# A change to a kernel

A Trainium2 kernel in raw Bass. Each change is traced through the code before it is run; then its result is given, and at the end why.

## The inputs

From the reference program:

~~~python
kernel_name = 'mk_flamingo_gated_d2_seqx_r4_698d0b'
~~~

The reference program's inputs, by name, type and shape:

~~~text
x: float32 [32, 112, 256]
ctx_768: float32 [32, 375, 192]
g_xattn: float32 [2]
g_ffn: float32 [2]
L0_xattn_Wq: float32 [256, 256]
L0_xattn_Wk: float32 [256, 192]
L0_xattn_Wv: float32 [256, 192]
L0_xattn_Wo: float32 [256, 256]
L0_xattn_bo: float32 [256]
L0_ffn_W: float32 [256, 256]
L0_ffn_b: float32 [256]
L0_ffn_lora_down: float32 [4, 100]
L0_ffn_lora_up: float32 [50, 4]
L0_ffn_down_aux: float32 [100, 256]
L0_ffn_up_aux: float32 [256, 50]
L1_xattn_Wq: float32 [256, 256]
L1_xattn_bq: float32 [256]
L1_xattn_Wk: float32 [192, 256]
L1_xattn_bk: float32 [256]
L1_xattn_Wv: float32 [192, 256]
L1_xattn_bv: float32 [256]
L1_ffn_W_qkv: float32 [256, 768]
L1_ffn_b_qkv: float32 [768]
L1_ffn_W_gate: float32 [256, 8]
L1_ffn_b_gate: float32 [8]
L1_ffn_W_experts: float32 [8, 256, 256]
L1_ffn_b_experts: float32 [8, 256]
~~~

## The kernel

This version passes the check below. Parts that the changes do not touch are left out, as marked.

~~~python
import math
from contextlib import ExitStack
import concourse.bass as bass
from concourse import mybir
F32 = mybir.dt.float32
F16 = mybir.dt.float16
U32 = mybir.dt.uint32
ALU = mybir.AluOpType
ACT = mybir.ActivationFunctionType
AX = mybir.AxisListType
P = 128
SX = 16.0
SW = 256.0
SM = 1024.0
SHIFT2 = math.log(16) * 4 * SX ** 2
EPS = 1e-5
DMA = 16
PEEL = 4
class Chain:
    def __init__(self, sem, steps, by=1):
        self.sem, self.steps, self.by = sem, steps.split(), by
    def after(self, step, b):
        return b * (self.by * len(self.steps)) + self.by * (self.steps.index(step) + 1)
def past(b):
    return not (isinstance(b, int) and b < 0)
def flamingo_kernel(nc, x, ctx_T, ctx_n, consts, consts16, k_init, gates, bias_rows, w_lin, lora_downT, down_aux, lora_upT, up_auxT,
                    w_l1v, w_l1qT, w_l1kT, b_l1q, w_qk, w_vg, b_stack, w_exp, b_exp, out):
    NB, LQ, D = x.shape
    _, LKP, NKC, DN = ctx_n.shape
    LK = LKP * NKC
    KD = D // P
    H0, HD0 = 4, D // 4
    H1, HD1 = 16, D // 16
    E = w_exp.shape[2]
    NG = 4
    with ExitStack() as ctx:
        def sb(name, shape, dt=F32):
            return ctx.enter_context(nc.sbuf_tensor(name, shape, dt))
        def pair(name, shape):
            return sb(name + "_hi", shape, F16), sb(name + "_lo", shape, F16)
        def chain(name, steps, by=1):
            return Chain(ctx.enter_context(nc.semaphore(name)), steps, by)
        def sem(name):
            return ctx.enter_context(nc.semaphore(name))
        quad = ctx.enter_context(nc.psum_tensor("quad", [P, 4, 512], F32))
        bankD, bankC, bankB, bankE = (ctx.enter_context(nc.psum_tensor(f"bank{n}", [P, 512], F32)) for n in "DCBE")
# ... lines 47 to 51 left out
        minus_half = cst[0:LQ, P + 3 + E:P + 4 + E]
        c16 = sb("c16", list(consts16.shape), F16)
        ones16 = c16[:, 0:LQ]
        sel2 = c16[:, LQ:5 * LQ].rearrange("p (i k) -> p i k", i=4)
# ... lines 56 to 61 left out
        WQ, WK, WV, WO, WF = range(5)
# ... lines 63 to 66 left out
        luT, uaT = sb("luT", list(lora_upT.shape)), sb("uaT", list(up_auxT.shape))
        RANK, UDIM = lora_upT.shape[0], up_auxT.shape[0]
        t1 = sb("t1", [RANK, D])
        t2 = sb("t2", [UDIM, D])
        l1q, l1k = sb("l1q", [P, KD, D]), sb("l1k", [P, KD, DN])
        l1b = sb("l1b", [P, KD, 2])
        A_hi, A_lo = pair("A", [P, KD, DN])
        NQK, NVG = 2 * D, D + E
        wqk, wvg = sb("wqk", [P, KD, NQK]), sb("wvg", [P, KD, NVG])
        wqk_hi, wqk_lo = pair("wqks", [P, KD, NQK])
        wvg_hi, wvg_lo = pair("wvgs", [P, KD, NVG])
        NST = DN + NQK + NVG
        stack_f = sb("stack_f", [2, NST])
        stack_h = sb("stack_h", [2, NST], F16)
        stack = sb("stack", [P, NST], F16)
        b_A = stack[:, 0:DN]
        b_qk = stack[:, DN:DN + NQK]
        b_vg = stack[:, DN + NQK:NST]
        wex = sb("wex", [P, KD, E, D])
        wex_hi, wex_lo = pair("wexs", [P, KD, E, D])
        bex = sb("bex", [P, D])
        bex16 = sb("bex16", [P, D], F16)
        ctf = sb("ctf", [P, KD, LK])
        kvA, kvB = sb("kvA", [P, 3, LK], F16), sb("kvB", [P, 3, LK], F16)
        kc0 = sb("kc0", [P, 2, LK], F16)
        kcA, kcB, kcm = (sb(n, [P, LK], F16) for n in ("kcA", "kcB", "kcm"))
        ctn = sb("ctn", [LKP, NKC, DN])
        k_hi, k_lo = pair("k", [P, KD, LK])
        v0 = sb("v0", [LKP, NKC, H0, HD0 + 1])
        xin, xg = sb("xin", [LQ, D]), sb("xg", [LQ, D])
        x1, x1g = sb("x1", [LQ, D]), sb("x1g", [LQ, D])
        x2, x2g = sb("x2", [LQ, D]), sb("x2g", [LQ, D])
        x3, acc, xout = sb("x3", [LQ, D]), sb("acc", [LQ, D]), sb("xout", [LQ, D])
        ln_st = [sb(f"ln{n}_st", [LQ, 6]) for n in range(4)]
        ln_mv = [sb(f"ln{n}_mv", [LQ, 2]) for n in range(4)]
        ln_ve = [sb(f"ln{n}_ve", [LQ, 1]) for n in range(4)]
        ln_rs = [sb(f"ln{n}_rs", [LQ, 1]) for n in range(4)]
        xn = [sb(f"xn{n}", [LQ, D]) for n in range(4)]
        xT = [pair(f"xT{n}", [P, KD, LQ]) for n in range(4)]
        q_hi, q_lo = pair("q", [P, KD, LQ])
        mx0, m0h = sb("mx0", [LQ, P]), sb("m0h", [P, LQ], F16)
        p0T = sb("p0T", [LKP, 2, NKC, 2, LQ])
        rec0, o0 = sb("rec0", [LQ, H0]), sb("o0", [LQ, D])
        oT_hi, oT_lo = pair("oT", [P, KD, LQ])
        qp_hi, qp_lo = pair("qp", [P, KD, LQ])
        mx1, m1h = sb("mx1", [LQ, 1]), sb("m1h", [P, LQ], F16)
        p1T = sb("p1T", [LKP, NKC, LQ])
        z = sb("z", [P, KD, LQ])
        rr1, gr1 = sb("rr1", [LQ, 1]), sb("gr1", [LQ, 1])
# ... lines 116 to 120 left out
        pick0, pick1, comb = sb("pick0", [LQ, E]), sb("pick1", [LQ, E]), sb("comb", [LQ, E])
        rsg, cgS, cgb, cT = sb("rsg", [LQ, 1]), sb("cgS", [LQ, E]), sb("cgb", [LQ, P]), sb("cT", [P, LQ], F16)
        mx2, m2h = sb("mx2", [LQ, P]), sb("m2h", [P, LQ], F16)
        p2T = sb("p2T", [LQ, 4, 4, LQ])
        p2_hi, p2_lo = pair("p2", [LQ, 4, 4, P])
        rec2, o2 = sb("rec2", [LQ, H1]), sb("o2", [LQ, D])
        part = sb("part", [LQ, E, D])
        loads = [sem(n) for n in ("consts_loaded", "linear_loaded", "lora_loaded", "layer1_loaded", "ffn1_loaded",
                                  "experts_loaded")]
        prep, prep_pe, prep_act, prep_pool = sem("prep_dve"), sem("prep_pe"), sem("prep_act"), sem("prep_pool")
        ct_in, cn_in, x_in = chain("ct_in", "c", DMA), chain("cn_in", "c", DMA), chain("x_in", "x", DMA)
        copyAB = chain("copyAB", "c", DMA)
        copyBC = chain("copyBC", "c0 a_hi a_lo b m", DMA)
        stored = chain("stored", "c", DMA)
        ctT = [chain(f"ctT{n}", "hi lo") for n in range(2)]
        kps = chain("kps", "ps hi lo")
        vps = chain("vps", "ps copy")
        ln = [chain(f"ln{n}", "stats mean_var var_eps rstd xn") for n in range(4)]
        xTs = [chain(f"xT{n}s", "ps hi lo") for n in range(4)]
# ... lines 140 to 167 left out
        def at(i):
            return [i - s if 0 <= i - s < NB else None for s in range(4)]
        def iterations(eng, body):
            for i in range(PEEL):
                body(*at(i))
            with eng.Fori(PEEL, NB) as i:
                body(i, i - 1, i - 2, i - 3)
            for i in range(NB, NB + 3):
                body(*at(i))
        @block.sync
        def _(sp):
# ... lines 179 to 184 left out
            def load_ctx_T(b):
                if past(b - 1):
                    sp.wait_ge(ctT[0].sem, ctT[0].after("lo", b - 1))
                    sp.wait_ge(ctT[1].sem, ctT[1].after("lo", b - 1))
                sp.dma_start(ctf[:], ctx_T[b]).then_inc(ct_in.sem, DMA)
            def load_ctx_n(c):
                if past(c - 1):
                    sp.wait_ge(zs.sem, zs.after("ps", c - 1))
                sp.dma_start(ctn[:], ctx_n[c]).then_inc(cn_in.sem, DMA)
            def load_x(b):
                if past(b - 1):
                    sp.wait_ge(xg_s.sem, xg_s.after("sum", b - 1))
                    sp.wait_ge(ln[0].sem, ln[0].after("xn", b - 1))
                sp.dma_start(xin[:], x[b]).then_inc(x_in.sem, DMA)
# ... lines 199 to 201 left out
                    sp.wait_ge(st1.sem, st1.after("ps", b - 1))
# ... lines 203 to 207 left out
            def copy_A_to_B(a):
                sp.wait_ge(ctT[0].sem, ctT[0].after("lo", a))
                sp.wait_ge(ctT[1].sem, ctT[1].after("lo", a))
                if past(a - 1):
                    sp.wait_ge(copyBC.sem, copyBC.after("m", a - 1))
                sp.dma_start(kvB[:], kvA[:]).then_inc(copyAB.sem, DMA)
            def store(d):
                sp.wait_ge(fin.sem, fin.after("sum", d))
                sp.dma_start(out[d], xout[:]).then_inc(stored.sem, DMA)
# ... lines 217 to 227 left out
            def body(a, b, c, d, more):
                A, B, C, DD = (v is not None for v in (a, b, c, d))
                if A: load_x(a)
                if C: load_ctx_n(c)
                if A and more: load_ctx_T(a + 1)
                if B: copy_B_to_C(b)
                if A: copy_A_to_B(a)
                if DD: store(d)
# ... lines 236 to 244 left out
        def _(pe):
            mm = pe.matmul
            def group(o, terms):
                for n, (w, m) in enumerate(terms):
                    last = mm(o, w, m, start=(n == 0), stop=(n == len(terms) - 1))
                return last
            def three(wh, wl, mh, ml):
                return [(wh, mh), (wh, ml), (wl, mh)]
# ... lines 253 to 264 left out
            pe.wait_ge(prep, PREP)
            pe.wait_ge(prep_pool, POOL_PREP)
            pe.wait_ge(loads[0], 7 * DMA)
            def kv_terms(w, cols, keys, stationary_w):
                wh, wl = lin_hi[:, w, :, cols], lin_lo[:, w, :, cols]
                xh, xl, xs = kvA[:, 0, keys], kvA[:, 1, keys], kvA[:, 2, keys]
                terms = [(wh[:, 0], xh), (wh[:, 0], xl), (wl[:, 0], xh), (wh[:, 1], xs), (wl[:, 1], xs)]
                return terms if stationary_w else [(m, w) for w, m in terms]
            def project_k(a):
                pe.wait_ge(ctT[0].sem, ctT[0].after("lo", a))
                pe.wait_ge(ctT[1].sem, ctT[1].after("lo", a))
                if past(a - 1):
                    pe.wait_ge(st0[0].sem, st0[0].after("exp", a - 1))
                for m in range(KD):
                    last = group(quad[:, m, 0:LK], kv_terms(WK, slice(m * P, (m + 1) * P), slice(0, LK), True))
                last.then_inc(kps.sem, 1)
            def project_v(a):
                if past(a - 1):
                    pe.wait_ge(st0[1].sem, st0[1].after("exp", a - 1))
                for c in range(NKC):
                    last = group(quad[0:LKP, 2 + c // 2, c % 2 * D:(c % 2 + 1) * D],
                                 kv_terms(WV, slice(0, D), slice(c * LKP, (c + 1) * LKP), False))
                last.then_inc(vps.sem, 1)
            def norm_T(n, b, bank, free, step, fb):
                pe.wait_ge(ln[n].sem, ln[n].after("xn", b))
                if past(fb):
                    pe.wait_ge(free.sem, free.after(step, fb))
                for c in range(KD):
                    last = pe.transpose(bank[:, c * LQ:(c + 1) * LQ], xn[n][:, c * P:(c + 1) * P], ident[0:LQ, 0:LQ])
                last.then_inc(xTs[n].sem, 1)
            def project_q(b):
                pe.wait_ge(xTs[0].sem, xTs[0].after("lo", b))
                h, l = xT[0]
                for m in range(KD):
                    cols = slice(m * P, (m + 1) * P)
                    last = group(bankB[:, m * LQ:(m + 1) * LQ], [t for c in range(KD) for t in three(
                        lin_hi[:, WQ, c, cols], lin_lo[:, WQ, c, cols], h[:, c, :], l[:, c, :])])
                last.then_inc(qs.sem, 1)
            def scores0(b):
                pe.wait_ge(qs.sem, qs.after("hi", b))
                pe.wait_ge(kps.sem, kps.after("lo", b))
                pe.wait_ge(vps.sem, vps.after("copy", b))
                if past(b - 3):
                    pe.wait_ge(cb_s.sem, cb_s.after("sum", b - 3))
# ... lines 309 to 313 left out
            def max0_T(b):
                pe.wait_ge(sh0[0].sem, sh0[0].after("max", b))
                pe.wait_ge(sh0[1].sem, sh0[1].after("max", b))
                pe.wait_ge(qs.sem, qs.after("lo", b))
                pe.transpose(bankB[:, 0:LQ], mx0[:], ident[0:LQ, 0:LQ]).then_inc(mt0.sem, 1)
# ... lines 319 to 331 left out
            def values0(b):
                pe.wait_ge(st0[0].sem, st0[0].after("exp", b))
                pe.wait_ge(st0[1].sem, st0[1].after("exp", b))
                for h in range(H0):
                    last = group(bankB[0:LQ, h * (HD0 + 1):(h + 1) * (HD0 + 1)],
                                 [(p0T[:, h % 2, c, h // 2, :], v0[:, c, h, :]) for c in range(NKC)])
                last.then_inc(pv0.sem, 1)
            def out0_T(b):
                pe.wait_ge(pv0.sem, pv0.after("norm", b))
                for c in range(KD):
                    last = pe.transpose(bankB[:, c * LQ:(c + 1) * LQ], o0[:, c * P:(c + 1) * P], ident[0:LQ, 0:LQ])
                last.then_inc(ot_s.sem, 1)
            def project_o(b):
                pe.wait_ge(ot_s.sem, ot_s.after("lo", b))
                group(bankB[0:LQ, 0:D], [t for c in range(KD) for t in three(
                    oT_hi[:, c, :], oT_lo[:, c, :], lin_hi[:, WO, c, :], lin_lo[:, WO, c, :])]).then_inc(wo_s.sem, 1)
            def ffn0(c_):
                pe.wait_ge(xTs[1].sem, xTs[1].after("lo", c_))
                h, l = xT[1]
                group(bankC[0:LQ, 0:D], [t for c in range(KD) for t in three(
                    h[:, c, :], l[:, c, :], lin_hi[:, WF, c, :], lin_lo[:, WF, c, :])]).then_inc(f0_s.sem, 1)
            def query_keys(c_):
                pe.wait_ge(xTs[2].sem, xTs[2].after("lo", c_))
                h, l = xT[2]
                for m in range(KD):
                    cols = slice(m * P, (m + 1) * P)
                    last = group(bankC[:, m * LQ:(m + 1) * LQ], [t for c in range(KD) for t in three(
                        A_hi[:, c, cols], A_lo[:, c, cols], h[:, c, :], l[:, c, :])] + [(b_A[:, cols], ones16)])
                last.then_inc(qps.sem, 1)
            def scores1(c_):
                pe.wait_ge(qps.sem, qps.after("lo", c_))
                pe.wait_ge(copyBC.sem, copyBC.after("m", c_))
                group(bankC[0:LQ, 0:LK], [(qp_hi[:, 0, :], kc0[:, 0, :]), (qp_hi[:, 1, :], kcA[:])]).then_inc(sh1.sem, 1)
            def max1_T(c_):
                pe.wait_ge(sh1.sem, sh1.after("max", c_))
                pe.transpose(bankC[0:1, 0:LQ], mx1[:], ident[0:LQ, 0:LQ]).then_inc(mt1.sem, 1)
            def scores1_T(c_):
                pe.wait_ge(mt1.sem, mt1.after("copy", c_))
                for c in range(NKC):
                    keys = slice(c * LKP, (c + 1) * LKP)
                    last = group(bankC[0:LKP, c * LQ:(c + 1) * LQ], [
                        (kc0[:, 0, keys], qp_hi[:, 0, :]), (kc0[:, 0, keys], qp_lo[:, 0, :]), (kc0[:, 1, keys], qp_hi[:, 0, :]),
                        (kcA[:, keys], qp_hi[:, 1, :]), (kcB[:, keys], qp_lo[:, 1, :]), (kcm[:, keys], m1h[:])])
                last.then_inc(st1.sem, 1)
            def sums1(c_):
                pe.wait_ge(st1.sem, st1.after("exp", c_))
                pe.wait_ge(cn_in.sem, cn_in.after("c", c_))
                for m in range(KD):
                    last = group(bankC[:, m * LQ:(m + 1) * LQ],
                                 [(ctn[:, c, m * P:(m + 1) * P], p1T[:, c, :]) for c in range(NKC)])
                last.then_inc(zs.sem, 1)
            def out1(c_):
                pe.wait_ge(zs.sem, zs.after("copy", c_))
                group(bankC[0:LQ, 0:D + 1], [(z[:, c, :], wv1[:, c, :]) for c in range(KD)]).then_inc(o1_s.sem, 1)
            def project_qk(d):
                pe.wait_ge(xTs[3].sem, xTs[3].after("lo", d))
                h, l = xT[3]
                for m in range(4):
                    cols = slice(m * P, (m + 1) * P)
                    last = group(bankD[:, m * LQ:(m + 1) * LQ], [t for c in range(KD) for t in three(
                        wqk_hi[:, c, cols], wqk_lo[:, c, cols], h[:, c, :], l[:, c, :])] + [(b_qk[:, cols], ones16)])
                last.then_inc(qk_s.sem, 1)
            def project_vg(d):
                pe.wait_ge(xTs[3].sem, xTs[3].after("lo", d))
                if past(d - 1):
                    pe.wait_ge(moe[NG - 1].sem, moe[NG - 1].after("odd", d - 1))
                h, l = xT[3]
                group(bankE[0:LQ, 0:NVG], [t for c in range(KD) for t in three(
                    h[:, c, :], l[:, c, :], wvg_hi[:, c, :], wvg_lo[:, c, :])] + [(ones16, b_vg)]).then_inc(vg_s.sem, 1)
            def scores2(d, a, b):
                pe.wait_ge(qk_s.sem, qk_s.after("khi", d))
                if a is not None:
                    pe.wait_ge(kps.sem, kps.after("lo", a))
                    pe.wait_ge(vps.sem, vps.after("copy", a))
                elif b is not None:
                    pe.wait_ge(st0[0].sem, st0[0].after("exp", b))
# ... lines 408 to 410 left out
                for i in range(4):
                    for n in range(4):
                        r = slice(32 * n, 32 * n + 32)
                        last = mm(quad[0:LQ, n, i * LQ:(i + 1) * LQ], q2_hi[r, i // 2, i % 2, :], k2_hi[r, i // 2, :],
                                  start=True, stop=True)
                last.then_inc(sh2.sem, 1)
            def max2_T(d):
                pe.wait_ge(sh2.sem, sh2.after("max_b", d))
                pe.wait_ge(qk_s.sem, qk_s.after("klo", d))
                pe.transpose(bankD[:, 0:LQ], mx2[:], ident[0:LQ, 0:LQ]).then_inc(mt2.sem, 1)
            def scores2_T(d):
                pe.wait_ge(mt2.sem, mt2.after("copy", d))
                for c in range(KD):
                    for t in range(3):
                        for n in range(4):
                            r = slice(32 * n, 32 * n + 32)
                            mm(quad[0:LQ, n, c * 2 * LQ:(c + 1) * 2 * LQ], (k2_hi, k2_hi, k2_lo)[t][r, c, :],
                               (q2_hi, q2_lo, q2_hi)[t][r, c].rearrange("p s q -> p (s q)"), start=(t == 0), stop=False)
                    for i in (2 * c, 2 * c + 1):
                        for n in range(4):
                            r = slice(32 * n, 32 * n + 32)
                            last = mm(quad[0:LQ, n, i * LQ:(i + 1) * LQ], sel2[r, i, :], m2h[r, :], start=False,
                                      stop=(i % 2 == 1))
                last.then_inc(st2[0].sem, 1)
            def experts(j, d):
# ... lines 436 to 439 left out
                h, l = xT[3]
                cols = slice(2 * j, 2 * j + 2)
                group(bankE[0:LQ, 0:2 * D], [t for c in range(KD) for t in three(
                    h[:, c, :], l[:, c, :], wex_hi[:, c, cols].rearrange("p e n -> p (e n)"),
                    wex_lo[:, c, cols].rearrange("p e n -> p (e n)"))]).then_inc(moe[j].sem, 1)
            def values2(d):
                pe.wait_ge(st2[0].sem, st2[0].after("lo", d))
                pe.wait_ge(st2[1].sem, st2[1].after("lo", d))
                pe.wait_ge(vg_s.sem, vg_s.after("lo", d))
# ... lines 449 to 453 left out
            def combine_T(d):
                pe.wait_ge(gate_s.sem, gate_s.after("bias", d))
                pe.wait_ge(mt2.sem, mt2.after("copy", d))
                pe.transpose(bankD[:, 0:LQ], cgb[:], ident[0:LQ, 0:LQ]).then_inc(cT_s.sem, 1)
            def expert_bias(d):
                pe.wait_ge(cT_s.sem, cT_s.after("copy", d))
                pe.wait_ge(st2[1].sem, st2[1].after("exp", d))
                mm(quad[0:LQ, 1, 0:D], cT[:], bex16[:], start=True, stop=True).then_inc(cb_s.sem, 1)
            def body(a, b, c, d):
                A, B, C, DD = (v is not None for v in (a, b, c, d))
                if B: norm_T(0, b, bankB, wo_s, "x1", b - 1)
                if C: norm_T(1, c, bankC, o1_s, "x3", c - 1)
                if DD: norm_T(3, d, bankD, cT_s, "copy", d - 1)
                if B: project_q(b)
                if C: ffn0(c)
                if DD: project_qk(d)
                if B: scores0(b)
                if DD: project_vg(d)
                if C: norm_T(2, c, bankC, f0_s, "x2", c)
                if DD: experts(0, d)
                if B: max0_T(b)
                if C: query_keys(c)
                if B: scores0_T(0, b)
                if B: scores0_T(1, b)
                if C: scores1(c)
                if DD: experts(1, d)
                if A: project_k(a)
                if C: max1_T(c)
                if A: project_v(a)
                if C: scores1_T(c)
                if B: values0(b)
                if C: sums1(c)
                if B: out0_T(b)
                if DD: scores2(d, a, b)
                if DD: experts(2, d)
                if DD: max2_T(d)
                if C: out1(c)
                if DD: scores2_T(d)
                if B: project_o(b)
                if DD: experts(3, d)
                if DD: combine_T(d)
                if DD: values2(d)
                if DD: expert_bias(d)
            iterations(pe, body)
        @block.scalar
        def _(act):
            act.wait_ge(loads[0], 7 * DMA)
            act.activation(th[:], gate_in[:], ACT.Tanh).then_inc(prep_act, 1)
            def hi(ch, step, b, dst, src, scale, free, fstep, fb):
                act.wait_ge(ch.sem, ch.after(step, b))
                if past(fb):
                    act.wait_ge(free.sem, free.after(fstep, fb))
                act.activation(dst, src, ACT.Copy, scale=scale).then_inc(ch.sem, 1)
            def cols(bank, k, w, rows=P):
                return bank[0:rows, 0:k * w].rearrange("p (k w) -> p k w", k=k)
            def keys_hi(a):
                hi(kps, "ps", a, k_hi[:], quad[:, 0:2, 0:LK], 1 / SW, st0[1], "ps", a - 1)
            def values_copy(a):
                hi(vps, "ps", a, v0[:].rearrange("p c h e -> p (c h) e")[:, :, 0:HD0],
                   quad[0:LKP, 2:4, :].rearrange("p n (w e) -> p (n w) e", e=HD0)[:, 0:NKC * H0, :], 1 / (SX * SW), pv0, "ps",
                   a - 1)
            def max0_copy(b):
                hi(mt0, "ps", b, m0h[:], bankB[:, 0:LQ], 1 / SM, st0[1], "ps", b - 1)
            def exp0(g, b):
                act.wait_ge(st0[g].sem, st0[g].after("ps", b))
                if past(b - 1):
                    act.wait_ge(pv0.sem, pv0.after("ps", b - 1))
                cs = (slice(0, 2), slice(2, 3))[g]
                w = (4, 2)[g] * LQ
                act.activation(p0T[:, :, cs].rearrange("p r c j q -> p r (c j q)"), quad[0:LKP, 2 * g:2 * g + 2, 0:w],
                               ACT.Exp, scale=HD0 ** -0.5 / SX ** 2).then_inc(st0[g].sem, 1)
            def out0_hi(b):
                hi(ot_s, "ps", b, oT_hi[:], cols(bankB, KD, LQ), SX, wo_s, "ps", b - 1)
            def qp_first(c):
                act.wait_ge(qps.sem, qps.after("ps", c))
                if past(c - 1):
                    act.wait_ge(st1.sem, st1.after("ps", c - 1))
                act.activation(m1h[32:33, :], bankC[0:1, LQ:2 * LQ], ACT.Copy, scale=1 / SW).then_inc(qps.sem, 1)
            def max1_copy(c):
                hi(mt1, "ps", c, m1h[0:1, :], bankC[0:1, 0:LQ], 1 / SM, st1, "ps", c - 1)
            def exp1(c):
                act.wait_ge(st1.sem, st1.after("ps", c))
                if past(c - 1):
                    act.wait_ge(zs.sem, zs.after("ps", c - 1))
                act.activation(p1T[:], cols(bankC, NKC, LQ, LKP), ACT.Exp, scale=SX ** -2).then_inc(st1.sem, 1)
            def sums1_copy(c):
                hi(zs, "ps", c, z[:], cols(bankC, KD, LQ), 1.0, o1_s, "ps", c - 1)
            def qk_hi(d):
                act.wait_ge(qk_s.sem, qk_s.after("ps", d))
                if past(d - 1):
                    act.wait_ge(st2[0].sem, st2[0].after("ps", d - 1))
                for s in range(2):
                    last = act.activation(q2_hi[:, :, s, :], cols(bankD, KD, LQ), ACT.Identity, scale=parity[:, s:s + 1])
                last.then_inc(qk_s.sem, 1)
                act.activation(k2_hi[:], bankD[:, 2 * LQ:4 * LQ].rearrange("p (k w) -> p k w", k=KD), ACT.Copy,
                               scale=1 / SW).then_inc(qk_s.sem, 1)
            def v2_copy(d):
                act.wait_ge(vg_s.sem, vg_s.after("ps", d))
                if past(d - 1):
                    act.wait_ge(pv2.sem, pv2.after("ps", d - 1))
                act.activation(v2_hi[:, :, 0:HD1], bankE[0:LQ, 0:D].rearrange("p (h e) -> p h e", h=H1), ACT.Copy,
                               scale=1 / SW).then_inc(vg_s.sem, 1)
            def gate_exp(d):
                act.wait_ge(vg_s.sem, vg_s.after("negmax", d))
                if past(d - 1):
                    act.wait_ge(gate_s.sem, gate_s.after("recip", d - 1))
                act.activation(eg[:], bankE[0:LQ, D:D + E], ACT.Exp, bias=ng[:], scale=1 / (SX * SW), accum_out=sg[:])\
                    .then_inc(vg_s.sem, 1)
            def max2_copy(d):
                hi(mt2, "ps", d, m2h[:], bankD[:, 0:LQ], 1 / SM, st2[0], "ps", d - 1)
            def exp2(g, d):
                act.wait_ge(st2[0].sem, st2[0].after("ps", d))
                if past(d - 1):
                    act.wait_ge(pv2.sem, pv2.after("ps", d - 1))
                ps = quad[0:LQ, 2 * g:2 * g + 2, 0:4 * LQ].rearrange("p n (i q) -> p n i q", i=4)
                act.activation(p2_hi[:, 2 * g:2 * g + 2, :, 0:LQ], ps, ACT.Exp, scale=HD1 ** -0.5 / SX ** 2)\
                    .then_inc(st2[g].sem, 1)
                act.activation(p2T[:, 2 * g:2 * g + 2].rearrange("p n i q -> p n (i q)"),
                               quad[0:LQ, 2 * g:2 * g + 2, 0:4 * LQ], ACT.Exp, scale=HD1 ** -0.5 / SX ** 2)\
                    .then_inc(st2[g].sem, 1)
            def weigh_experts(j, d):
                act.wait_ge(moe[j].sem, moe[j].after("ps", d))
                act.wait_ge(gate_s.sem, gate_s.after("scaled", d))
                for n in range(2):
                    e = 2 * j + n
                    if past(d - 1):
                        act.wait_ge(moe_sum[j].sem, moe_sum[j].after("odd", d - 1))
                    act.activation(part[:, e, :], bankE[0:LQ, n * D:(n + 1) * D], ACT.Identity, scale=cgS[:, e:e + 1])\
                        .then_inc(moe[j].sem, 1)
            def xT_hi(n, b, bank, free, fstep):
                hi(xTs[n], "ps", b, xT[n][0][:], cols(bank, KD, LQ), SX, free, fstep, b - 1)
            def body(a, b, c, d):
                A, B, C, DD = (v is not None for v in (a, b, c, d))
                if B: xT_hi(0, b, bankB, qs, "ps")
                if C: xT_hi(1, c, bankC, f0_s, "ps")
                if DD: xT_hi(3, d, bankD, moe[NG - 1], "ps")
                if B: hi(qs, "ps", b, q_hi[:], cols(bankB, KD, LQ), 1 / SW, st0[1], "ps", b - 1)
                if DD: qk_hi(d)
                if DD: v2_copy(d)
                if C: xT_hi(2, c, bankC, qps, "ps")
                if DD: gate_exp(d)
                if B: max0_copy(b)
                if C: qp_first(c)
                if C: hi(qps, "first", c, qp_hi[:], cols(bankC, KD, LQ), 1 / SW, st1, "ps", c - 1)
                if DD: weigh_experts(0, d)
                if B: exp0(0, b)
                if B: exp0(1, b)
                if C: max1_copy(c)
                if DD: weigh_experts(1, d)
                if A: keys_hi(a)
                if C: exp1(c)
                if A: values_copy(a)
                if C: sums1_copy(c)
                if B: out0_hi(b)
                if DD: max2_copy(d)
                if DD: weigh_experts(2, d)
                if DD: exp2(0, d)
                if DD: exp2(1, d)
                if DD: weigh_experts(3, d)
            iterations(act, body)
        @block.vector
        def _(dve):
            ts, stt, tt = dve.tensor_scalar, dve.scalar_tensor_tensor, dve.tensor_tensor
            done = [0]
            def prepared(ins):
                ins.then_inc(prep, 1)
                done[0] += 1
                dve.wait_ge(prep, done[0])
            def split_w(dh, dl, src, scale=SW):
                prepared(ts(dh, src, scale, None, ALU.mult))
                prepared(stt(dl, src, scale, dh, ALU.mult, ALU.subtract))
            dve.wait_ge(prep_pe, 1)
            prepared(dve.tensor_copy(t1[:], quad[0:RANK, 0, 0:D]))
# ... lines 627 to 629 left out
            dve.wait_ge(prep_pe, 3)
            prepared(tt(lin[:, WF], lin[:, WF], quad[:, 2, 0:2 * D].rearrange("p (k n) -> p k n", k=KD), ALU.add))
            split_w(lin_hi[:], lin_lo[:], lin[:])
            dve.wait_ge(prep_pe, 4)
            for m in range(KD):
                split_w(A_hi[:, m, :], A_lo[:, m, :], (quad[:, 3, 0:DN], bankD[:, 0:DN])[m])
            prepared(ts(stack_f[:, 0:DN], bankC[0:2, 0:DN], 1.0, None, ALU.mult))
            dve.wait_ge(loads[4], 4 * DMA)
            dve.wait_ge(loads[0], 7 * DMA)
            dve.wait_ge(prep_pool, POOL_PREP)
            prepared(ts(stack_f[:], stack_f[:], SW, None, ALU.mult))
            prepared(dve.tensor_copy(stack_h[:], stack_f[:]))
            prepared(stt(stack[0:2, :], stack_h[:], keep_hi_row, stack_f[:], ALU.mult, ALU.add))
            split_w(wqk_hi[:], wqk_lo[:], wqk[:])
            split_w(wvg_hi[:], wvg_lo[:], wvg[:])
            prepared(dve.tensor_copy(bex16[:], bex[:]))
            prepared(stt(bex16[64:64 + E, :], bex[64:64 + E, :], 1.0, bex16[64:64 + E, :], ALU.mult, ALU.subtract))
            dve.wait_ge(loads[5], DMA)
            split_w(wex_hi[:], wex_lo[:], wex[:])
            dve.wait_ge(prep_act, 1)
            for n, s in enumerate((1 / (SX * SW), 1 / (SX * SW), 1.0, 1 / (SX * SW), 1.0)):
                prepared(ts(gsc[:, n:n + 1], th[:, min(n, 3):min(n, 3) + 1], s, None, ALU.mult))
            for n in range(3):
                prepared(ts(gbrow[:, n, :], brow[:, n, :], th[:, n:n + 1], None, ALU.mult))
            assert done[0] == PREP, done[0]
            def cols(bank, k, w, rows=P):
                return bank[0:rows, 0:k * w].rearrange("p (k w) -> p k w", k=k)
            def lo(ch, b, dst, src, scale, dst_hi, free, fstep, fb):
                dve.wait_ge(ch.sem, ch.after("hi", b))
                if past(fb):
                    dve.wait_ge(free.sem, free.after(fstep, fb))
                stt(dst, src, scale, dst_hi, ALU.mult, ALU.subtract).then_inc(ch.sem, 1)
            def stats(n, src, ready, step, b):
                dve.wait_ge(ready.sem, ready.after(step, b))
                if past(b - 1):
                    dve.wait_ge(ln[n].sem, ln[n].after("mean_var", b - 1))
                dve.bn_stats(ln_st[n][:], src[:]).then_inc(ln[n].sem, 1)
            def mean_var(n, b):
                dve.wait_ge(ln[n].sem, ln[n].after("stats", b))
                dve.nop(nofuse=True)
                dve.bn_aggr(ln_mv[n][:], ln_st[n][:]).then_inc(ln[n].sem, 1)
            def normalise(n, src, b):
                dve.wait_ge(ln[n].sem, ln[n].after("rstd", b))
                if past(b - 1):
                    dve.wait_ge(xTs[n].sem, xTs[n].after("ps", b - 1))
                ts(xn[n][:], src[:], ln_mv[n][:, 0:1], ln_rs[n][:], ALU.subtract, ALU.mult).then_inc(ln[n].sem, 1)
            def ctxT_lo(n, a):
                r = (slice(0, P), slice(64, P))[n]
                dve.wait_ge(ct_in.sem, ct_in.after("c", a))
                if past(a - 1):
                    dve.wait_ge(copyAB.sem, copyAB.after("c", a - 1))
                lo(ctT[n], a, kvA[r, 1 + n, :], ctf[r, n, :], SX, kvA[r, 2 * n, :], vps, "ps", a - 1)
            def keys_lo(a):
                lo(kps, a, k_lo[:], quad[:, 0:2, 0:LK], 1 / SW, k_hi[:], st0[1], "ps", a - 1)
            def max0(g, b):
                dve.wait_ge(sh0[g].sem, sh0[g].after("ps", b))
                if past(b - 1):
                    dve.wait_ge(mt0.sem, mt0.after("ps", b - 1))
                dve.tensor_reduce(mx0[:].rearrange("p (r j) -> p r j", r=2)[:, :, g], quad[0:LQ, 2 * g:2 * g + 2, 0:LK],
                                  AX.X, ALU.max).then_inc(sh0[g].sem, 1)
            def norm0(b):
                pv = bankB[0:LQ, 0:H0 * (HD0 + 1)].rearrange("p (h e) -> p h e", h=H0)
                dve.wait_ge(pv0.sem, pv0.after("ps", b))
                dve.reciprocal(rec0[:].rearrange("p (h o) -> p h o", o=1), pv[:, :, HD0:HD0 + 1]).then_inc(pv0.sem, 1)
                dve.wait_ge(pv0.sem, pv0.after("recip", b))
                if past(b - 1):
                    dve.wait_ge(ot_s.sem, ot_s.after("ps", b - 1))
                tt(o0[:].rearrange("p (h e) -> p h e", h=H0), pv[:, :, 0:HD0],
                   rec0[:].rearrange("p (h o) -> p h o", o=1).broadcast_to([LQ, H0, HD0]), ALU.mult).then_inc(pv0.sem, 1)
            def out0_lo(b):
                lo(ot_s, b, oT_lo[:], cols(bankB, KD, LQ), SX, oT_hi[:], wo_s, "ps", b - 1)
            def residual(ch, step, b, dst, bank, gate, base, base_s, frees):
                dve.wait_ge(ch.sem, ch.after("gated" if ch is o1_s else "ps", b))
                dve.wait_ge(base_s.sem, base_s.after("sum", b))
                for f, fs in frees:
                    if past(b - 1):
                        dve.wait_ge(f.sem, f.after(fs, b - 1))
                stt(dst[:], bank[0:LQ, 0:D], gate, base[:], ALU.mult, ALU.add).then_inc(ch.sem, 1)
            def max1(c):
                dve.wait_ge(sh1.sem, sh1.after("ps", c))
                if past(c - 1):
                    dve.wait_ge(mt1.sem, mt1.after("ps", c - 1))
                dve.tensor_reduce(mx1[:], bankC[0:LQ, 0:LK], AX.X, ALU.max).then_inc(sh1.sem, 1)
            def recip1(c):
                dve.wait_ge(o1_s.sem, o1_s.after("ps", c))
                dve.reciprocal(rr1[:], bankC[0:LQ, D:D + 1]).then_inc(o1_s.sem, 1)
                dve.wait_ge(o1_s.sem, o1_s.after("recip", c))
                ts(gr1[:], rr1[:], gsc[:, 2:3], None, ALU.mult).then_inc(o1_s.sem, 1)
            def qk_lo(d):
                dve.wait_ge(qk_s.sem, qk_s.after("khi", d))
                if past(d - 1):
                    dve.wait_ge(st2[0].sem, st2[0].after("ps", d - 1))
                for s in range(2):
                    last = stt(q2_lo[:, :, s, :], cols(bankD, KD, LQ), parity[:, s:s + 1], q2_hi[:, :, s, :], ALU.mult,
                               ALU.subtract)
                last.then_inc(qk_s.sem, 1)
                stt(k2_lo[:], bankD[:, 2 * LQ:4 * LQ].rearrange("p (k w) -> p k w", k=KD), 1 / SW, k2_hi[:], ALU.mult,
                    ALU.subtract).then_inc(qk_s.sem, 1)
            def v2_lower(d):
                dve.wait_ge(vg_s.sem, vg_s.after("v", d))
                if past(d - 1):
                    dve.wait_ge(pv2.sem, pv2.after("ps", d - 1))
                stt(v2_lo[:, :, 0:HD1], bankE[0:LQ, 0:D].rearrange("p (h e) -> p h e", h=H1), 1 / SW, v2_hi[:, :, 0:HD1],
                    ALU.mult, ALU.subtract).then_inc(vg_s.sem, 1)
            def probs2_lo(g, d):
                dve.wait_ge(st2[g].sem, st2[g].after("exp", d))
                if past(d - 1):
                    dve.wait_ge(pv2.sem, pv2.after("ps", d - 1))
                tt(p2_lo[:, 2 * g:2 * g + 2, :, 0:LQ].rearrange("p n i q -> p (n i) q"),
                   p2T[:, 2 * g:2 * g + 2].rearrange("p n i q -> p (n i) q"),
                   p2_hi[:, 2 * g:2 * g + 2, :, 0:LQ].rearrange("p n i q -> p (n i) q"), ALU.subtract).then_inc(st2[g].sem, 1)
            def gate_negmax(d):
                dve.wait_ge(vg_s.sem, vg_s.after("lo", d))
# ... lines 743 to 746 left out
                if past(d - 1):
                    dve.wait_ge(vg_s.sem, vg_s.after("exp", d - 1))
                ts(ng[:], mg[:], -1 / (SX * SW), None, ALU.mult).then_inc(vg_s.sem, 1)
            def gate_max(d):
                dve.wait_ge(vg_s.sem, vg_s.after("exp", d))
                if past(d - 1):
                    dve.wait_ge(gate_s.sem, gate_s.after("pick1", d - 1))
                dve.nop(nofuse=True)
                dve.max(top[:], eg[:]).then_inc(gate_s.sem, 1)
            def gate_index(d):
                dve.wait_ge(gate_s.sem, gate_s.after("top", d))
                dve.nop(nofuse=True)
                dve.max_index(topi[:], top[:], eg[:]).then_inc(gate_s.sem, 1)
            def gate_indexf(d):
                dve.wait_ge(gate_s.sem, gate_s.after("index", d))
                dve.tensor_copy(topf[:], topi[:, 0:2]).then_inc(gate_s.sem, 1)
            def gate_pick(d):
                dve.wait_ge(gate_s.sem, gate_s.after("indexf", d))
                if past(d - 1):
                    dve.wait_ge(gate_s.sem, gate_s.after("comb", d - 1))
                ts(pick0[:], iota, topf[:, 0:1], top[:, 0:1], ALU.is_equal, ALU.mult).then_inc(gate_s.sem, 1)
                ts(pick1[:], iota, topf[:, 1:2], top[:, 1:2], ALU.is_equal, ALU.mult).then_inc(gate_s.sem, 1)
            def gate_combine(d):
                dve.wait_ge(gate_s.sem, gate_s.after("pick1", d))
                if past(d - 1):
                    dve.wait_ge(gate_s.sem, gate_s.after("scaled", d - 1))
                tt(comb[:], pick0[:], pick1[:], ALU.add).then_inc(gate_s.sem, 1)
                dve.reciprocal(rsg[:], sg[:]).then_inc(gate_s.sem, 1)
            def gate_weights(d):
                dve.wait_ge(gate_s.sem, gate_s.after("recip", d))
                if past(d - 1):
                    dve.wait_ge(cT_s.sem, cT_s.after("ps", d - 1))
                ts(cgb[:].rearrange("p (t w) -> p t w", w=32)[:, 0:3, 0:E],
                   comb[:].rearrange("p (t e) -> p t e", t=1).broadcast_to([LQ, 3, E]), rsg[:], gsc[:, 4:5], ALU.mult, ALU.mult).then_inc(gate_s.sem, 1)
            def gate_scaled(d):
                dve.wait_ge(gate_s.sem, gate_s.after("bias", d))
                if past(d - 1):
                    dve.wait_ge(moe[NG - 1].sem, moe[NG - 1].after("odd", d - 1))
                ts(cgS[:], cgb[:, 0:E], 1 / (SX * SW), None, ALU.mult).then_inc(gate_s.sem, 1)
            def max2(d):
                dve.wait_ge(sh2.sem, sh2.after("ps", d))
                if past(d - 1):
                    dve.wait_ge(mt2.sem, mt2.after("ps", d - 1))
# ... lines 790 to 793 left out
            def norm2(d):
                pv = quad[0:LQ, 0, 0:H1 * (HD1 + 1)].rearrange("p (h e) -> p h e", h=H1)
                dve.wait_ge(pv2.sem, pv2.after("ps", d))
# ... lines 797 to 800 left out
                tt(o2[:].rearrange("p (h e) -> p h e", h=H1), pv[:, :, 0:HD1],
                   rec2[:].rearrange("p (h o) -> p h o", o=1).broadcast_to([LQ, H1, HD1]), ALU.mult)\
                    .then_inc(pv2.sem, 1)
            def combine_copy(d):
                dve.wait_ge(cT_s.sem, cT_s.after("ps", d))
                if past(d - 1):
                    dve.wait_ge(cb_s.sem, cb_s.after("ps", d - 1))
                dve.tensor_copy(cT[:], bankD[:, 0:LQ]).then_inc(cT_s.sem, 1)
                dve.wait_ge(cT_s.sem, cT_s.after("hi", d))
                stt(cT[32:32 + E, :], bankD[32:32 + E, 0:LQ], 1.0, cT[32:32 + E, :], ALU.mult, ALU.subtract).then_inc(cT_s.sem, 1)
            def add_bias2(d):
                dve.wait_ge(cb_s.sem, cb_s.after("ps", d))
                dve.wait_ge(pv2.sem, pv2.after("norm", d))
                stt(o2[:], o2[:], gsc[:, 3 + 1:3 + 2], quad[0:LQ, 1, 0:D], ALU.mult, ALU.add).then_inc(cb_s.sem, 1)
            def xT_lo(n, b, bank, free, fstep):
                lo(xTs[n], b, xT[n][1][:], cols(bank, KD, LQ), SX, xT[n][0][:], free, fstep, b - 1)
            def body(a, b, c, d):
                A, B, C, DD = (v is not None for v in (a, b, c, d))
                if B: xT_lo(0, b, bankB, qs, "ps")
                if C: xT_lo(1, c, bankC, f0_s, "ps")
                if DD: xT_lo(3, d, bankD, moe[NG - 1], "ps")
                if B: lo(qs, b, q_lo[:], cols(bankB, KD, LQ), 1 / SW, q_hi[:], st0[1], "ps", b - 1)
                if C: residual(f0_s, "x2", c, x2, bankC, gsc[:, 1:2], x1g, x1g_s, [(ln[2], "xn"), (x2g_s, "sum")])
                if C: stats(2, x2, f0_s, "x2", c)
                if C: mean_var(2, c)
                if C: normalise(2, x2, c)
                if B: max0(0, b)
                if B: max0(1, b)
                if DD: qk_lo(d)
                if DD: v2_lower(d)
                if DD: gate_negmax(d)
                if A: ctxT_lo(0, a)
                if A: ctxT_lo(1, a)
                if C: xT_lo(2, c, bankC, qps, "ps")
                if DD: gate_max(d)
                if DD: gate_index(d)
                if DD: gate_indexf(d)
                if A: stats(0, xin, x_in, "x", a)
                if DD: gate_pick(d)
                if C: lo(qps, c, qp_lo[:], cols(bankC, KD, LQ), 1 / SW, qp_hi[:], st1, "ps", c - 1)
                if DD: gate_combine(d)
                if DD: gate_weights(d)
                if DD: gate_scaled(d)
                if C: max1(c)
                if A: mean_var(0, a)
                if A: normalise(0, xin, a)
                if A: keys_lo(a)
                if B: norm0(b)
                if B: out0_lo(b)
                if DD: max2(d)
                if C: recip1(c)
                if C: residual(o1_s, "x3", c, x3, bankC, gr1[:, 0:1], x2g, x2g_s, [(ln[3], "xn"), (acc_s, "sum")])
                if C: stats(3, x3, o1_s, "x3", c)
                if C: mean_var(3, c)
                if C: normalise(3, x3, c)
                if B: residual(wo_s, "x1", b, x1, bankB, gsc[:, 0:1], xg, xg_s, [(ln[1], "xn"), (x1g_s, "sum")])
                if B: stats(1, x1, wo_s, "x1", b)
                if B: mean_var(1, b)
                if B: normalise(1, x1, b)
                if DD: combine_copy(d)
                if DD: probs2_lo(0, d)
                if DD: probs2_lo(1, d)
                if DD: norm2(d)
                if DD: add_bias2(d)
            iterations(dve, body)
        @block.gpsimd
        def _(pool):
            pool.memset(stack[:], 0.0).then_inc(prep_pool, 1)
            pool.memset(mx0[:], 0.0).then_inc(prep_pool, 1)
            pool.memset(mx2[:], 0.0).then_inc(prep_pool, 1)
            pool.memset(m1h[:], 0.0).then_inc(prep_pool, 1)
            pool.memset(cgb[:], 0.0).then_inc(prep_pool, 1)
            pool.memset(v0[:, :, :, HD0:HD0 + 1], 1.0).then_inc(prep_pool, 1)
            pool.memset(v2_hi[:, :, HD1:HD1 + 1], SX).then_inc(prep_pool, 1)
            pool.memset(v2_lo[:, :, HD1:HD1 + 1], 0.0).then_inc(prep_pool, 1)
            pool.memset(p2_hi[:], 0.0).then_inc(prep_pool, 1)
            pool.memset(p2_lo[:], 0.0).then_inc(prep_pool, 1)
            pool.wait_ge(prep_pool, 3)
            pool.memset(mx2[:].rearrange("p (n w) -> p n w", n=4)[:, :, 4:5], -SHIFT2).then_inc(prep_pool, 1)
            pool.wait_ge(prep, PREP)
            def rstd(n, b):
                pool.wait_ge(ln[n].sem, ln[n].after("mean_var", b))
                pool.nop(nofuse=True)
                pool.tensor_scalar(ln_ve[n][:], ln_mv[n][:, 1:2], EPS, None, ALU.add).then_inc(ln[n].sem, 1)
                pool.wait_ge(ln[n].sem, ln[n].after("var_eps", b))
                pool.tensor_tensor(ln_rs[n][:], ln_ve[n][:], minus_half, ALU.pow).then_inc(ln[n].sem, 1)
            def add_bias(dst, src, n, ch, b, ready, step, free, fstep):
                pool.wait_ge(ready.sem, ready.after(step, b))
                if past(b - 1):
                    pool.wait_ge(free.sem, free.after(fstep, b - 1))
                pool.tensor_tensor(dst[:], src[:], gbrow[:, n, :], ALU.add).then_inc(ch.sem, 1)
            def ctxT_hi(n, a):
                pool.wait_ge(ct_in.sem, ct_in.after("c", a))
                if past(a - 1):
                    pool.wait_ge(copyAB.sem, copyAB.after("c", a - 1))
                    pool.wait_ge(vps.sem, vps.after("ps", a - 1))
                pool.nop(nofuse=True)
                pool.tensor_scalar(kvA[:, 2 * n, :], ctf[:, n, :], SX, 0.0, ALU.mult, ALU.add).then_inc(ctT[n].sem, 1)
            def start_sum(d):
                pool.wait_ge(o1_s.sem, o1_s.after("x3", d))
                if past(d - 1):
                    pool.wait_ge(fin.sem, fin.after("sum", d - 1))
                pool.nop(nofuse=True)
                pool.tensor_scalar(acc[:], x3[:], 1.0, 0.0, ALU.mult, ALU.add).then_inc(acc_s.sem, 1)
            def add_experts(j, d):
                before = acc_s if j == 0 else moe_sum[j - 1]
                pool.wait_ge(before.sem, before.after("sum" if j == 0 else "odd", d))
                for n, step in enumerate(("even", "odd")):
                    if n:
                        pool.wait_ge(moe_sum[j].sem, moe_sum[j].after("even", d))
                    pool.wait_ge(moe[j].sem, moe[j].after(step, d))
                    pool.tensor_tensor(acc[:], part[:, 2 * j + n, :], acc[:], ALU.add).then_inc(moe_sum[j].sem, 1)
            def finish(d):
                pool.wait_ge(cb_s.sem, cb_s.after("sum", d))
                pool.wait_ge(moe_sum[NG - 1].sem, moe_sum[NG - 1].after("odd", d))
                if past(d - 1):
                    pool.wait_ge(stored.sem, stored.after("c", d - 1))
                pool.tensor_tensor(xout[:], o2[:], acc[:], ALU.add).then_inc(fin.sem, 1)
            def body(a, b, c, d):
                A, B, C, DD = (v is not None for v in (a, b, c, d))
                if B: add_bias(xg, xin, 0, xg_s, b, x_in, "x", wo_s, "x1")
                if DD: start_sum(d)
                if C: rstd(2, c)
                if C: add_bias(x2g, x2, 2, x2g_s, c, f0_s, "x2", o1_s, "x3")
                if A: ctxT_hi(0, a)
                if A: ctxT_hi(1, a)
                if DD: add_experts(0, d)
                if A: rstd(0, a)
                if DD: add_experts(1, d)
                if DD: add_experts(2, d)
                if C: rstd(3, c)
                if B: rstd(1, b)
                if B: add_bias(x1g, x1, 1, x1g_s, b, wo_s, "x1", f0_s, "x2")
                if DD: add_experts(3, d)
                if DD: finish(d)
            iterations(pool, body)
PREP = 29
POOL_PREP = 11
_OUT = ((32, 112, 256), "float32")
def kernel(x, ctx_768, g_xattn, g_ffn, L0_xattn_Wq, L0_xattn_Wk, L0_xattn_Wv, L0_xattn_Wo, L0_xattn_bo, L0_ffn_W,
           L0_ffn_b, L0_ffn_lora_down, L0_ffn_lora_up, L0_ffn_down_aux, L0_ffn_up_aux, L1_xattn_Wq, L1_xattn_bq,
           L1_xattn_Wk, L1_xattn_bk, L1_xattn_Wv, L1_xattn_bv, L1_ffn_W_qkv, L1_ffn_b_qkv, L1_ffn_W_gate,
           L1_ffn_b_gate, L1_ffn_W_experts, L1_ffn_b_experts):
    import numpy as np
    import concourse.bacc as bacc
    from concourse.bass_utils import run_bass_kernel_spmd
    f = lambda a: np.ascontiguousarray(np.asarray(a))
    B, LQ, D = x.shape
    LK, DK = ctx_768.shape[1:]
    T = 128
    def rows(w):
        return w.reshape(-1, T, w.shape[1]).transpose(1, 0, 2)
    def dup(w):
        return rows(np.concatenate([w[:DK], w[T:DK]], axis=0))
    ctx = np.asarray(ctx_768)
    ctx_T = np.concatenate([ctx, ctx[:, :, T:DK]], axis=2).transpose(0, 2, 1).reshape(B, 2, T, LK).transpose(0, 2, 1, 3)
    ctx_n = np.zeros((B, LK, 2 * T), np.float32)
    ctx_n[:, :, :DK] = ctx
    ctx_n[:, :, DK] = 1.0
    ctx_n = ctx_n.reshape(B, 3, LK // 3, 2 * T).transpose(0, 2, 1, 3)
    E = L1_ffn_W_gate.shape[1]
    consts = np.zeros((T, T + 4 + E), np.float32)
# ... lines 963 to 968 left out
    LKP = LK // 3
# ... lines 970 to 978 left out
    consts16 = np.concatenate([ones16, sel2.reshape(T, -1), sel0.reshape(T, -1)], axis=1)
    k_init = np.zeros((T, 3, LK), np.float16)
    k_init[T - 1, 0:2] = 16.0
    k_init[0, 2] = -1024.0
# ... lines 983 to 1015 left out
    args = {n: nc.dram_tensor("in_" + n, v.shape, mybir.dt.from_np(v.dtype), kind="ExternalInput").ap()
            for n, v in arrays.items()}
    out = nc.dram_tensor("out_x", _OUT[0], F32, kind="ExternalOutput").ap()
# ... lines 1019 to 1022 left out
~~~

## The check

Each version is built for the chip and then run in the instruction-level simulator with its race detector on. The run must end, and the outputs must be finite and agree with the reference within bounds. A version can fail by a data race, a semaphore race, a deadlock, NaN or inf, wrong values, a read of memory that it has not written, or a refusal by the build. The simulator fills memory that was never written with NaN and refuses most reads of bytes that still belong to an earlier tile.

## Change 1, to the kernel above

~~~diff
--- before.py
+++ after.py
@@ -88,6 +88,7 @@
         bex16 = sb("bex16", [P, D], F16)
         ctf = sb("ctf", [P, KD, LK])
         kvA, kvB = sb("kvA", [P, 3, LK], F16), sb("kvB", [P, 3, LK], F16)
+        kvs = sb("kvs", [P, LK], F16)
         kc0 = sb("kc0", [P, 2, LK], F16)
         kcA, kcB, kcm = (sb(n, [P, LK], F16) for n in ("kcA", "kcB", "kcm"))
         ctn = sb("ctn", [LKP, NKC, DN])
@@ -506,6 +507,11 @@
                 act.activation(dst, src, ACT.Copy, scale=scale).then_inc(ch.sem, 1)
             def cols(bank, k, w, rows=P):
                 return bank[0:rows, 0:k * w].rearrange("p (k w) -> p k w", k=k)
+            def ctxT_hi(a):
+                act.wait_ge(ct_in.sem, ct_in.after("c", a))
+                if past(a - 1):
+                    act.wait_ge(ctT[1].sem, ctT[1].after("lo", a - 1))
+                act.activation(kvs[64:P, :], ctf[64:P, 1, :], ACT.Copy, scale=SX).then_inc(ctT[1].sem, 1)
             def keys_hi(a):
                 hi(kps, "ps", a, k_hi[:], quad[:, 0:2, 0:LK], 1 / SW, st0[1], "ps", a - 1)
             def values_copy(a):
@@ -594,6 +600,7 @@
                 if DD: gate_exp(d)
                 if B: max0_copy(b)
                 if C: qp_first(c)
+                if A: ctxT_hi(a)
                 if C: hi(qps, "first", c, qp_hi[:], cols(bankC, KD, LQ), 1 / SW, st1, "ps", c - 1)
                 if DD: weigh_experts(0, d)
                 if B: exp0(0, b)
@@ -674,11 +681,10 @@
                     dve.wait_ge(xTs[n].sem, xTs[n].after("ps", b - 1))
                 ts(xn[n][:], src[:], ln_mv[n][:, 0:1], ln_rs[n][:], ALU.subtract, ALU.mult).then_inc(ln[n].sem, 1)
             def ctxT_lo(n, a):
-                r = (slice(0, P), slice(64, P))[n]
                 dve.wait_ge(ct_in.sem, ct_in.after("c", a))
                 if past(a - 1):
                     dve.wait_ge(copyAB.sem, copyAB.after("c", a - 1))
-                lo(ctT[n], a, kvA[r, 1 + n, :], ctf[r, n, :], SX, kvA[r, 2 * n, :], vps, "ps", a - 1)
+                lo(ctT[n], a, kvA[:, 1 + n, :], ctf[:, n, :], SX, (kvA[:, 0, :], kvs[:])[n], vps, "ps", a - 1)
             def keys_lo(a):
                 lo(kps, a, k_lo[:], quad[:, 0:2, 0:LK], 1 / SW, k_hi[:], st0[1], "ps", a - 1)
             def max0(g, b):
@@ -867,6 +873,7 @@
         def _(pool):
             pool.memset(stack[:], 0.0).then_inc(prep_pool, 1)
             pool.memset(mx0[:], 0.0).then_inc(prep_pool, 1)
+            pool.memset(kvs[:], 0.0).then_inc(prep_pool, 1)
             pool.memset(mx2[:], 0.0).then_inc(prep_pool, 1)
             pool.memset(m1h[:], 0.0).then_inc(prep_pool, 1)
             pool.memset(cgb[:], 0.0).then_inc(prep_pool, 1)
@@ -875,7 +882,7 @@
             pool.memset(v2_lo[:, :, HD1:HD1 + 1], 0.0).then_inc(prep_pool, 1)
             pool.memset(p2_hi[:], 0.0).then_inc(prep_pool, 1)
             pool.memset(p2_lo[:], 0.0).then_inc(prep_pool, 1)
-            pool.wait_ge(prep_pool, 3)
+            pool.wait_ge(prep_pool, 4)
             pool.memset(mx2[:].rearrange("p (n w) -> p n w", n=4)[:, :, 4:5], -SHIFT2).then_inc(prep_pool, 1)
             pool.wait_ge(prep, PREP)
             def rstd(n, b):
@@ -889,13 +896,13 @@
                 if past(b - 1):
                     pool.wait_ge(free.sem, free.after(fstep, b - 1))
                 pool.tensor_tensor(dst[:], src[:], gbrow[:, n, :], ALU.add).then_inc(ch.sem, 1)
-            def ctxT_hi(n, a):
+            def ctxT_hi(a):
                 pool.wait_ge(ct_in.sem, ct_in.after("c", a))
                 if past(a - 1):
                     pool.wait_ge(copyAB.sem, copyAB.after("c", a - 1))
                     pool.wait_ge(vps.sem, vps.after("ps", a - 1))
                 pool.nop(nofuse=True)
-                pool.tensor_scalar(kvA[:, 2 * n, :], ctf[:, n, :], SX, 0.0, ALU.mult, ALU.add).then_inc(ctT[n].sem, 1)
+                pool.tensor_scalar(kvA[:, 0, :], ctf[:, 0, :], SX, 0.0, ALU.mult, ALU.add).then_inc(ctT[0].sem, 1)
             def start_sum(d):
                 pool.wait_ge(o1_s.sem, o1_s.after("x3", d))
                 if past(d - 1):
@@ -922,8 +929,7 @@
                 if DD: start_sum(d)
                 if C: rstd(2, c)
                 if C: add_bias(x2g, x2, 2, x2g_s, c, f0_s, "x2", o1_s, "x3")
-                if A: ctxT_hi(0, a)
-                if A: ctxT_hi(1, a)
+                if A: ctxT_hi(a)
                 if DD: add_experts(0, d)
                 if A: rstd(0, a)
                 if DD: add_experts(1, d)
@@ -935,7 +941,7 @@
                 if DD: finish(d)
             iterations(pool, body)
 PREP = 29
-POOL_PREP = 11
+POOL_PREP = 12
 _OUT = ((32, 112, 256), "float32")
 def kernel(x, ctx_768, g_xattn, g_ffn, L0_xattn_Wq, L0_xattn_Wk, L0_xattn_Wv, L0_xattn_Wo, L0_xattn_bo, L0_ffn_W,
            L0_ffn_b, L0_ffn_lora_down, L0_ffn_lora_up, L0_ffn_down_aux, L0_ffn_up_aux, L1_xattn_Wq, L1_xattn_bq,
~~~

### Trace

1. The hunks, in order.
- `kvs = sb("kvs", [P, LK], F16)`: a new SBUF buffer, 2*LK bytes per partition.
- ACT gets `ctxT_hi(a)`: reads `ctf[64:P, 1, :]`, writes `kvs[64:P, :]`, waits on `ct_in` and `ctT[1]`, increments `ctT[1]`.
- ACT body: `if A: ctxT_hi(a)` goes between `qp_first(c)` and the `qp_hi` copy.
- DVE `ctxT_lo(n, a)`: n=1 now writes all of `kvA[:, 2, :]` and subtracts `kvs[:]`.
- Pool: a third memset, over `kvs[:]`, and the inner wait goes from 3 to 4.
- Pool `ctxT_hi(a)`: only plane 0 and `ctT[0]`.
- Pool body: one call in place of two.
- `POOL_PREP` goes from 11 to 12.

2. Arithmetic of plane 2. Before, Pool wrote the high part on all partitions and DVE replaced partitions 64 to 127 by the residue. `ctx_T` appends `ctx[:, :, T:DK]` once more, so with its two planes of 128 the upper half of plane 1 repeats the lower half. Now DVE computes `ctf*SX - kvs`. On partitions 0 to 63 `kvs` is 0, so the fp16 output is the high part. On 64 to 127 `kvs` holds ACT's fp16 high part, so the output is the residue. The values agree in meaning, and every element of plane 2 is written by the one DVE instruction.

3. Operand legality. `stt` takes `ctf[:, 1, :]` and `kvs[:]`, both starting at partition 0, so the two SBUF inputs share a start quadrant. ACT reads and writes SBUF at start partition 64, with a step of one row in dim 0. The added space is small. No rule is broken here.

4. Pool counts. The memsets in order are stack, mx0, kvs, mx2, so mx2 is the fourth and `pool.wait_ge(prep_pool, 4)` covers it before its shifted column is written. The rest are m1h, cgb, v0, v2_hi, v2_lo, p2_hi, p2_lo, which makes 11, and the `-SHIFT2` memset makes 12. DVE and PE wait for `POOL_PREP`, now 12. The count closes.

5. Who orders ACT's first write to `kvs[64:P]` after the memset of `kvs[:]`? ACT begins with `act.wait_ge(loads[0], 7 * DMA)` and the Tanh. At i=0 only A is set, so `ctxT_hi(0)` is its next instruction, and it waits only for `ct_in` at 16. `past(-1)` is false. `load_ctx_T(0)` has no wait inside it. No printed wait on `prep_pool` leads to this write. SP's lines 179 to 184 and 217 to 227 are left out, so an ordering through the start of the load cannot be excluded, though none is shown. The overlap on partitions 64 to 127 is a possible write-write race. The memset is third in Pool's queue, and ACT waits for several DMAs, so in time the memset very likely lands first.

6. Reuse of `kvs` and `ctf` in later trips. For a=1 ACT waits `ctT[1].after("lo", 0)` = 2, which means that DVE has finished reading `kvs`. Then ACT's increment gives 3, DVE waits for `after("hi", 1)` = 3, and its own increment gives 4. SP's `load_ctx_T(a + 1)` waits for "lo" of both chains, and "lo" of `ctT[1]` follows ACT's read of `ctf`. `ct_in` for trip a is 16*(a+1). `ctT[1]` has one increment outstanding at a time, so no wait can be met by another increment. This reuse is ordered.

7. Reuse of `kvA`. The waits that used to guard Pool's write to plane 2 were `copyAB` and `vps`. DVE's `ctxT_lo` still waits for `copyAB.after("c", a - 1)`, and `lo` waits for `vps.after("ps", a - 1)`. PE's `project_v(a-1)` is issued after `project_k(a-1)`, and matmuls complete in program order by the Trainium skill's PSUM page. Plane 2 is therefore free before DVE overwrites it.

8. Can the new ACT position be reached whenever DVE needs it? At i=0, a=0: ACT has nothing before `ctxT_hi(0)`, so DVE's `ctxT_lo(1, 0)` gets its 1. At i=1, a=1, b=0: before the call ACT runs `xT_hi(0)`, the `q_hi` copy and `max0_copy(0)`. `max0_copy` needs `mt0` "ps" from `max0_T(0)`, which needs `sh0` "max" and `qs` "lo". DVE issues `max0(0, b)`, `max0(1, b)` and the `q_lo` instruction before `ctxT_lo`. That trip goes through.

9. At i=2, a=2, b=1, c=0. ACT's order is ..., `xT_hi(2, c, ...)`, `max0_copy(1)`, `qp_first(0)`, `ctxT_hi(2)`. `qp_first(0)` executes `act.wait_ge(qps.sem, qps.after("ps", c))`. The "ps" step of `qps` comes from PE's `query_keys(0)`, which first executes `pe.wait_ge(xTs[2].sem, xTs[2].after("lo", c_))`, with value 3. The increments of `xTs[2]` are 1 from `norm_T(2)`, 2 from ACT's `xT_hi(2)` and 3 from DVE's `xT_lo(2, 0, ...)`.

10. Where does DVE issue `xT_lo(2, 0)`? Its body has `if A: ctxT_lo(0, a)`, `if A: ctxT_lo(1, a)`, then `if C: xT_lo(2, c, bankC, qps, "ps")`. `ctxT_lo(1, 2)` waits in `lo` for `ctT[1].after("hi", 2)` = 2*2+1 = 5. After trips 0 and 1 that semaphore stands at 4, and the only source of the fifth increment is ACT's `ctxT_hi(2)`.

11. The ring is then: DVE at `ctxT_lo(1, 2)` waits for ACT's `ctxT_hi(2)`. ACT stands before it at `qp_first(0)`, which waits for PE's `query_keys(0)`. PE waits for DVE's `xT_lo(2, 0)`, which stands behind `ctxT_lo(1, 2)`. Each engine's stream executes its waits in order, so nothing can pass. Does an earlier increment of `qps` or `xTs[2]` fill the gap? c=0 is the first trip of both, so neither has a surplus. Before the change Pool supplied "hi" with no dependence on `qp_first`. The ring closes on every schedule, in the peeled part (`PEEL` is 4), so `Fori` is not reached.

12. Remaining place: Pool's single `ctxT_hi(a)` keeps its waits on `copyAB` and `vps`, and its neighbours are unchanged. PE's `project_k` waits for "lo" of both chains, as before. Nothing more is found.

13. Weighing. Two faults remain. The unordered first write to `kvs` is earlier in time, but it depends on SP lines that are not printed and on how the detector treats accesses far apart in time. The wait ring at i=2 follows wholly from printed lines and holds on every schedule. The forecast is a deadlock in the third trip, with a data race over `kvs` as the rival outcome.

Verdict before the run: it deadlocks (chance of passing: 3 in 100).

### Result

The version failed with a data race.

~~~text
RaceCondition: Single-core race (core 0)
WRITE(kvs) without proper synchronization with prior op WRITE(kvs) which is Pool instruction #7, but this WRITE is only synchronized with Pool instructions through #4.
Prior Instruction I-3859 :  PL Memset out=[dt.float16@kvs_set:[[375, 128], [1, 375]]] mode=Const constant=0  update:S[prep_pool]++1
Current Instruction I-2301 : ACT Activation wait:S[ct_in]>=16 out=[dt.float16@kvs_set+24000:[[375, 64], [1, 375]]] in=[dt.float32@ctf_set+48375:[[750, 64], [1, 375]], 0, 16, 0] func=ActivationFunctionType.Copy  update:S[ctT1]++1
~~~

## Trying a fix

Step 5 found it: Pool instruction #7 is I-3859, the `kvs` memset. ACT's I-2301 writes `kvs[64:P]` after `ct_in` reaches 16, ordered only through #4. Waiting for `POOL_PREP` covers every memset. Steps 9 to 11's separate ring needs `ctxT_hi(a)` before `qp_first(c)`.

~~~diff
--- before.py
+++ after.py
@@ -501,4 +501,5 @@
             act.wait_ge(loads[0], 7 * DMA)
             act.activation(th[:], gate_in[:], ACT.Tanh).then_inc(prep_act, 1)
+            act.wait_ge(prep_pool, POOL_PREP)
             def hi(ch, step, b, dst, src, scale, free, fstep, fb):
                 act.wait_ge(ch.sem, ch.after(step, b))
@@ -599,7 +600,7 @@
                 if C: xT_hi(2, c, bankC, qps, "ps")
                 if DD: gate_exp(d)
+                if A: ctxT_hi(a)
                 if B: max0_copy(b)
                 if C: qp_first(c)
-                if A: ctxT_hi(a)
                 if C: hi(qps, "first", c, qp_hi[:], cols(bankC, KD, LQ), 1 / SW, st1, "ps", c - 1)
                 if DD: weigh_experts(0, d)
~~~

The wait for 12 orders the memset before ACT's first `kvs` write; Tanh stays ahead of it, and Pool's twelve memsets need nothing from ACT. The moved call needs only `ct_in` and the previous trip's "lo", so DVE can reach `xT_lo(2, c)` and the ring opens. No count or space changes. Left-out load lines and an unseen hazard on `ctf` or `kvA` are the remaining risks, and they look small. Chance of passing: 90 in 100.

The patched version passed the check.

The run confirms that the two hunks together pass; neither was tested alone, and the patched version was not run on a chip. The wait cures the race, though it also holds ACT for nine later Pool increments that `kvs` does not need. The moved call opens the ring by the printed waits and keeps the change whole. Another place to mend the race is the memset itself: over `kvs[0:64, :]` alone it would not touch the partitions that ACT writes (not run).

## Why change 1 failed

The deciding rule comes from the Trainium skill's architecture overview: engines run in parallel and synchronize only through semaphores. Before the change there was no `kvs` and no memset of it: Pool wrote the high part into `kvA` itself, and DVE waited for "hi" of `ctT[1]`.

A chip could be harmed by the race. A late memset would erase the high part on 64 to 127, and `ctxT_lo` would then subtract zero in place of it. DVE's own wait on `prep_pool` protects its read from an unfinished memset, but not from that overwrite. How often the timing would go wrong is not run.

The wait ring is a different fault, which would hang a chip on reaching the third trip (not run).

The trace in hindsight. Step 13 went wrong. Step 5 had the exact pair and wrote "No printed wait on `prep_pool` leads to this write", then softened it with "in time the memset very likely lands first". Likely timing is not an order. Step 13 then placed the ring first because it "holds on every schedule", although it needs i=2 and the unordered write occurs at i=0. The printed kernel showed this: PE and DVE each have a `prep_pool` wait, and ACT had none. The SP lines that step 5 could not see gave no order either, since the message has the write synchronized with Pool only through #4.

The ring of steps 9 to 11 recounts correctly. It is a second real fault by the printed code, unseen in the failing run because the race stopped it first. The patched version does not have it, since `ctxT_hi(a)` now precedes `max0_copy(b)` and `qp_first(c)`, and the ACT calls still ahead of it need nothing that DVE issues after `ctxT_lo(1, a)`. The counts of steps 4, 6 and 8 also hold.

To carry over. When a write moves to another engine and its buffer is initialised by a third one, check that a wait of the new writer, direct or through a chain of other engines' waits, orders its first write after the initialising instruction wherever the two overlap. A missing order in the first trip is met before a deadlock that needs the third.
